# A change to a kernel

A Trainium2 kernel in raw Bass. Each change is traced through the code before it is run; then its result is given, and at the end why.

## The inputs

From the reference program:

~~~python
kernel_name = 'mk_xattn_ffn_d1_seqx_r4_c53b2c'
~~~

The reference program's inputs, by name, type and shape:

~~~text
x: float32 [4, 512, 512]
ctx_512: float32 [4, 512, 128]
L0_xattn_Wq: float32 [128, 128]
L0_xattn_Wk: float32 [128, 128]
L0_xattn_gamma_raw: float32 []
L0_ffn_w_gate: float32 [2048, 512]
L0_ffn_w_up: float32 [2048, 512]
L0_ffn_w_down: float32 [512, 2048]
~~~

## The kernel

This version passes the check below.

~~~python
from contextlib import ExitStack
import concourse.bass as bass
from concourse import mybir
P = 128
F32 = mybir.dt.float32
BF16 = mybir.dt.bfloat16
I32 = mybir.dt.int32
I8 = mybir.dt.int8
ALU = mybir.AluOpType
ACT = mybir.ActivationFunctionType
AX = mybir.AxisListType
RMAX = bass.bass_isa.ReduceOp.max
MAGIC = 12582912.0
BIG = 3.0e38
HEADS, TOP_K_RATIO = 4, 0.3
LN_EPS, RMS_EPS, Q_EPS = 1e-5, 1e-6, 1e-5
def build(nc, x, ctx_h, Wq, Wk, gamma_raw, w_gate, w_up, w_down, out):
    B, N, D = x.shape
    DM = ctx_h.shape[2]
    F = w_gate.shape[0]
    NT = N // P
    KD = D // P
    NU = F // 512
    KF = F // P
    TILES = B * NT
    GROUP = 2048
    K_TOP = max(1, int(N * TOP_K_RATIO))
    SIM_SCALE = 1.0 / (float(DM // HEADS) ** 0.5 * HEADS)
    AIM = K_TOP - 4.5
    START_Z = 0.525
    STEPS = (1 / 170, 1 / 250, 1 / 250, 1 / 500)
    LAST_STEP = 20
    LEAD = 6
    BISECTIONS = 300
    assert NT == 4 and DM == P and NU == 4 and N == D == 512
    with ExitStack() as stack:
        def sb(name, shape, dt=F32):
            return stack.enter_context(nc.sbuf_tensor(name, shape, dt))
        def ps(name, shape, dt=F32):
            return stack.enter_context(nc.psum_tensor(name, shape, dt))
        def sem(name):
            return stack.enter_context(nc.semaphore(name))
        X = sb("X", [P, B, NT, D])
        C = sb("C", [P, B, NT, DM])
        WgT = sb("WgT", [P, F // P, KD, P], BF16)
        WuT = sb("WuT", [P, F // P, KD, P], BF16)
        WdT = sb("WdT", [P, KF, D], BF16)
        identf = sb("identf", [P, P])
        onesf = sb("onesf", [P, P])
        wqk = sb("wqk", [P, 2, DM])
        M = sb("M", [P, DM])
        iota8 = sb("iota8", [P, 8])
        halfc = sb("halfc", [P, 8])
        gam = sb("gam", [P, 8])
        wsum = sb("wsum", [P, 3, 4])
        wm = sb("wm", [P, 3])
        ws = sb("ws", [P, 3])
        S0 = sb("S0", [P, 4 * GROUP])
        S1 = sb("S1", [P, 4 * GROUP])
        wq_b = sb("wq_b", [P, 2, GROUP], BF16)
        S0b = S0[:, :].bitcast(BF16)
        hq = S0b[:, 0:2 * F].rearrange("p (a f) -> p a f", a=2)
        hqT = S0b[:, 2 * F:4 * F].rearrange("p (a k m) -> p a k m", a=2, k=KF)
        junk_w = WdT[:, :, :].rearrange("p k d -> p (k d)").rearrange("p (g f) -> p g f", g=4)
        h = S1[:, 0:2 * F].rearrange("p (a f) -> p a f", a=2)
        yh = S1[:, 2 * F:3 * F]
        sg = S1[:, 3 * F:3 * F + 1024].rearrange("p (a f) -> p a f", a=2)
        junk_a = S1[:, 3 * F + 1024:4 * F].bitcast(I8).rearrange("p (a f) -> p a f", a=4)
        hT = sb("hT", [P, N])
        GT = sb("GT", [P, N])
        sim = sb("sim", [P, NT, N])
        xc = sb("xc", [P, NT, N])
        sig_a = sb("sig_a", [P, NT, N])
        sig_b = wq_b[:, :, :].rearrange("p a f -> p (a f)").bitcast(F32).rearrange("p (t n) -> p t n", t=NT)
        SIG = [sig_a, sig_a, sig_b, sig_a]
        mask = sb("mask", [P, N])
        below = sb("below", [P, N])
        junk_s = sb("junk_s", [P, NT, N], I8)
        qx = sb("qx", [P, NT, D], BF16)
        xqT = sb("xqT", [P, NT, KD, P], BF16)
        bnx = sb("bnx", [P, NT, 6])
        mvx = sb("mvx", [P, NT, 2])
        bns = sb("bns", [P, NT, 6])
        mvs = sb("mvs", [P, NT, 2])
        lnc = sb("lnc", [P, 4, NT])
        srch = sb("srch", [P, 8, NT])
        sd, nthr, thr_t, cs, c_fin, idx, thr, ptmp = (srch[:, k, :] for k in range(8))
        m8 = sb("m8", [P, NT, 8])
        pick = sb("pick", [P, NT, 8])
        miss = sb("miss", [P, 2])
        flag = sb("flag", [P, 2])
        brk = sb("brk", [P, 8])
        xs = sb("xs", [P, 12, NT])
        sumx, nmean, ssx, amx, var_x, rr, m_x, dx, inv_x, qsx, su_x = (xs[:, k, :] for k in range(11))
        gsc = sb("gsc", [P, 2, NT])
        usc = sb("usc", [P, 2, NT])
        su2 = sb("su2", [P, 2, NT])
        ssh = sb("ssh", [P, 4, 2])
        am4 = sb("am4", [P, 4, NU])
        amh = sb("amh", [P, 4])
        hsc = sb("hsc", [P, 8])
        qh = sb("qh", [P, 4])
        dh = sb("dh", [P, 4])
        G = [ps(f"G{k}", [P, 512]) for k in range(2)]
        U = [ps(f"U{k}", [P, 512]) for k in range(2)]
        DN = ps("DN", [P, 512])
        AT = ps("AT", [P, 512])
        SIM = ps("SIM", [P, 512])
        TR = ps("TR", [P, 512])
        TRB = [TR, AT]
        s_small = sem("s_small")
        s_ctx = sem("s_ctx")
        s_xin = [sem(f"s_xin{k}") for k in range(B)]
        s_win = [[sem(f"s_win{w}_{g}") for g in range(4)] for w in range(3)]
        s_const = sem("s_const")
        s_wabs = sem("s_wabs")
        s_wtot = sem("s_wtot")
        s_wscale = sem("s_wscale")
        s_wy_act = sem("s_wy_act")
        s_wy_pool = sem("s_wy_pool")
        dve_step = sem("dve_step")
        s_wq = sem("s_wq")
        s_wtg = [sem(f"s_wtg{k}") for k in range(2)]
        s_m = sem("s_m")
        s_msb = sem("s_msb")
        s_gam = sem("s_gam")
        s_gamc = sem("s_gamc")
        ctxT_psum = sem("ctxT_psum")
        hT_ready = sem("hT_ready")
        gt_psum = sem("gt_psum")
        GT_ready = sem("GT_ready")
        sim_psum = sem("sim_psum")
        sim_ready = sem("sim_ready")
        sig_ready = sem("sig_ready")
        xstat = sem("xstat")
        simstat = sem("simstat")
        thr_act = sem("thr_act")
        thr_dve = sem("thr_dve")
        cnt_act = sem("cnt_act")
        miss_ready = sem("miss_ready")
        flag_ready = sem("flag_ready")
        a_ready = sem("a_ready")
        w_ready = sem("w_ready")
        aT_psum = sem("aT_psum")
        x1_ready = sem("x1_ready")
        xc_ready = sem("xc_ready")
        ssx_ready = sem("ssx_ready")
        amx_ready = sem("amx_ready")
        rr_ready = sem("rr_ready")
        qsx_ready = sem("qsx_ready")
        xcoef = sem("xcoef")
        yx_ready = sem("yx_ready")
        qx_ready = sem("qx_ready")
        xqT_ready = [sem(f"xqT_ready{k}") for k in range(NT)]
        g_psum = sem("g_psum")
        u_psum = sem("u_psum")
        silu_done = sem("silu_done")
        mul_done = sem("mul_done")
        ssh_ready = sem("ssh_ready")
        amh_ready = sem("amh_ready")
        hcoef = sem("hcoef")
        yh_ready = sem("yh_ready")
        hq_ready = sem("hq_ready")
        hqT_ready = [sem(f"hqT_ready{k}") for k in range(2)]
        down_psum = sem("down_psum")
        final_done = sem("final_done")
        s_out = sem("s_out")
        W_ORDER = [(0, 2, 1, 3), (2, 3, 0, 1), (0, 1, 2, 3)]
        STAGE = [S0, S1, S0]
        block = stack.enter_context(nc.Block())
        def attention_slot(attn, slot):
            for a in range(1, B):
                k = slot + LEAD - NU * NT * (a - 1)
                if 0 <= k <= LAST_STEP:
                    attn(a, k)
        @block.sync
        def _(sp):
            sp.dma_start(C[:, :, :, :], ctx_h.rearrange("b (t p) d -> p b t d", p=P)).then_inc(s_ctx, 16)
            sp.dma_start(wqk[:, 0, :], Wq).then_inc(s_small, 16)
            sp.dma_start(wqk[:, 1, :], Wk).then_inc(s_small, 16)
            sp.dma_start(gam[:, 0:1], gamma_raw.to_broadcast([P, 1])).then_inc(s_small, 16)
            sp.dma_start(X[:, 0], x[0].rearrange("(t p) d -> p t d", p=P)).then_inc(s_xin[0], 16)
            for w, src in ((0, w_gate), (1, w_up)):
                for g in range(4):
                    sp.dma_start(STAGE[w][:, g * GROUP:(g + 1) * GROUP].rearrange("p (c d) -> p c d", d=D),
                                 src[g * 512:(g + 1) * 512, :].rearrange("(c p) d -> p c d", p=P)
                                 ).then_inc(s_win[w][g], 16)
            for k in range(1, B):
                sp.dma_start(X[:, k], x[k].rearrange("(t p) d -> p t d", p=P)).then_inc(s_xin[k], 16)
            def w_transposes(w, dst):
                for m, g in enumerate(W_ORDER[w]):
                    n = 4 * w + m
                    sp.wait_ge(s_wq, n + 1)
                    if n >= 1:
                        sp.wait_ge(s_wtg[(n - 1) % 2], 16 * ((n - 1) // 2 + 1))
                    if w < 2:
                        o = dst[:, 4 * g:4 * g + 4].rearrange("p c k m -> p (c k) m")
                    else:
                        o = dst[:, :, g * P:(g + 1) * P]
                    sp.dma_start_transpose(o, wq_b[:, n % 2, :]).then_inc(s_wtg[n % 2], 16)
                    if w == 0:
                        sp.dma_start(S0[:, g * GROUP:(g + 1) * GROUP],
                                     w_down[g * P:(g + 1) * P, :]).then_inc(s_win[2][g], 16)
            def xq(a):
                for j in range(NT):
                    sp.wait_ge(qx_ready, NT * a + j + 1)
                    if a:
                        sp.wait_ge(u_psum, NU * (NT * (a - 1) + j + 1))
                    sp.dma_start_transpose(xqT[:, j], qx[:, j, :]).then_inc(xqT_ready[j], 16)
            def store(i):
                sp.wait_ge(final_done, i + 1)
                b, t = divmod(i, NT)
                sp.dma_start(out[b, t * P:(t + 1) * P, :], X[:, b, t, :]).then_inc(s_out, 16)
            w_transposes(0, WgT)
            w_transposes(1, WuT)
            xq(0)
            w_transposes(2, WdT)
            for i in range(TILES):
                if i % NT == NT - 2 and i + 2 < TILES:
                    xq(i // NT + 1)
                sp.wait_ge(hq_ready, i + 1)
                if i >= 2:
                    sp.wait_ge(down_psum, i - 1)
                sp.dma_start_transpose(hqT[:, i % 2], hq[:, i % 2, :]).then_inc(hqT_ready[i % 2], 16)
                if i >= 3:
                    store(i - 3)
            store(TILES - 3)
            store(TILES - 2)
            store(TILES - 1)
            sp.wait_ge(s_out, 16 * TILES)
        @block.tensor
        def _(pe):
            def pre(a):
                if a >= 2:
                    pe.wait_ge(x1_ready, NT * (a - 1))
                for j in range(NT):
                    last = nc.tensor.transpose(AT[:, j * P:(j + 1) * P], C[:, a, j, :], identf[:, :])
                last.then_inc(ctxT_psum, 1)
            def pre_g(a):
                pe.wait_ge(hT_ready, a + 1)
                nc.tensor.matmul(AT[:, :], M[:, :], hT[:, :], start=True, stop=True).then_inc(gt_psum, 1)
            def sims(a, js):
                for j in js:
                    if j == 0:
                        pe.wait_ge(GT_ready, a + 1)
                    if NT * a + j:
                        pe.wait_ge(sim_ready, NT * a + j)
                    nc.tensor.matmul(SIM[:, :], GT[:, j * P:(j + 1) * P], hT[:, :],
                                     start=True, stop=True).then_inc(sim_psum, 1)
            def a_transposes(a, js):
                pe.wait_ge(a_ready, NT * a + NT)
                for j in js:
                    if j == 1 and a + 1 < B:
                        pe.wait_ge(GT_ready, a + 2)
                    if NT * a + j >= 2:
                        pe.wait_ge(x1_ready, NT * a + j - 1)
                    for s in range(NT):
                        last = nc.tensor.transpose(TRB[j % 2][:, s * P:(s + 1) * P], SIG[a][:, s, j * P:(j + 1) * P],
                                                   identf[:, :])
                    last.then_inc(aT_psum, 1)
            def attn_mid(a, k):
                if k in (1, 2):
                    sims(a, (2 * k - 1,))
            def attn(a, k):
                if k in (0, 1):
                    sims(a, (2 * k,))
                elif k == 9 and a + 1 < B:
                    pre(a + 1)
                elif k == 11 and a + 1 < B:
                    pre_g(a + 1)
                elif k in (16, 17):
                    a_transposes(a, (2 * (k - 16), 2 * (k - 16) + 1))
            def gate_up(i, n):
                b, t = divmod(i, NT)
                u = NU * i + n
                if n == 0:
                    pe.wait_ge(xqT_ready[t], 16 * (b + 1))
                if u >= 2:
                    pe.wait_ge(silu_done, u - 1)
                for k in range(KD):
                    last = nc.tensor.matmul(G[u % 2][:, :], xqT[:, t, k, :], WgT[:, 4 * n:4 * n + 4, k, :],
                                            start=(k == 0), stop=(k == KD - 1))
                last.then_inc(g_psum, 1)
                attention_slot(attn_mid, u)
                if u >= 2:
                    pe.wait_ge(mul_done, u - 1)
                for k in range(KD):
                    last = nc.tensor.matmul(U[u % 2][:, :], xqT[:, t, k, :], WuT[:, 4 * n:4 * n + 4, k, :],
                                            start=(k == 0), stop=(k == KD - 1))
                last.then_inc(u_psum, 1)
            def down(i):
                pe.wait_ge(hqT_ready[i % 2], 16 * (i // 2 + 1))
                if i:
                    pe.wait_ge(final_done, i)
                for k in range(KF):
                    last = nc.tensor.matmul(DN[:, :], hqT[:, i % 2, k, :], WdT[:, k, :],
                                            start=(k == 0), stop=(k == KF - 1))
                last.then_inc(down_psum, 1)
            pe.wait_ge(s_small, 48)
            pe.wait_ge(s_const, 5)
            nc.tensor.matmul(TR[:, 0:DM], wqk[:, 0, :], wqk[:, 1, :], start=True, stop=True).then_inc(s_m, 1)
            pe.wait_ge(s_ctx, 16)
            pre(0)
            pe.wait_ge(s_msb, 1)
            pre_g(0)
            sims(0, range(NT))
            def w_total(w):
                pe.wait_ge(s_wabs, 4 * (w + 1))
                if w:
                    pe.wait_ge(s_wscale, w)
                nc.tensor.matmul(DN[:, 0:4], onesf[:, :], wsum[:, w, :], start=True, stop=True).then_inc(s_wtot, 1)
            w_total(0)
            w_total(1)
            attn(0, 9)
            attn(0, 11)
            attn(0, 16)
            attn(0, 17)
            sims(1, range(NT))
            w_total(2)
            pe.wait_ge(s_wtg[0], 16 * 4)
            pe.wait_ge(s_wtg[1], 16 * 4)
            for i in range(TILES):
                for n in range(NU):
                    gate_up(i, n)
                    if n == 3 and i >= 2:
                        if i == 2:
                            pe.wait_ge(s_wtg[0], 16 * 6)
                            pe.wait_ge(s_wtg[1], 16 * 6)
                        down(i - 2)
                    attention_slot(attn, NU * i + n)
            down(TILES - 2)
            down(TILES - 1)
        @block.scalar
        def _(act):
            A = nc.scalar.activation
            def evac_hT(a):
                act.wait_ge(ctxT_psum, a + 1)
                A(hT[:, :], AT[:, :], ACT.Copy).then_inc(hT_ready, 1)
            def evac_GT(a):
                act.wait_ge(gt_psum, a + 1)
                A(GT[:, :], AT[:, :], ACT.Copy).then_inc(GT_ready, 1)
            def sims(a, js):
                for j in js:
                    act.wait_ge(sim_psum, NT * a + j + 1)
                    if j == 0 and a in (1, 3):
                        act.wait_ge(aT_psum, NT * min(a, 2))
                        act.wait_ge(w_ready, NT * min(a, 2))
                    if j == 0 and a == 2:
                        act.wait_ge(s_wtg[0], 16 * 6)
                        act.wait_ge(s_wtg[1], 16 * 6)
                    A(sim[:, j, :], SIM[:, :], ACT.Copy)
                    A(SIG[a][:, j, :], SIM[:, :], ACT.Tanh, scale=0.5).then_inc(sim_ready, 1)
            def counts(a, r):
                act.wait_ge(thr_act, 4 * a + r + 1)
                for j in range(NT):
                    A(junk_s[:, j, :], sim[:, j, :], ACT.Sign, bias=nthr[:, j:j + 1],
                      accum_out=cs[:, j:j + 1]).then_inc(cnt_act, 1)
            def x_squares(a):
                for j in range(NT):
                    act.wait_ge(xc_ready, NT * a + j + 1)
                    A(junk_s[:, j, :], xc[:, j, :], ACT.Square, accum_out=ssx[:, j:j + 1]).then_inc(ssx_ready, 1)
            def attn(a, k):
                if k in (1, 2):
                    sims(a, (2 * k - 2, 2 * k - 1))
                elif k in (4, 6, 8):
                    counts(a, (k - 4) // 2)
                elif k == 10:
                    if a + 1 < B:
                        evac_hT(a + 1)
                    counts(a, 3)
                elif k == 12 and a + 1 < B:
                    evac_GT(a + 1)
                elif k == 18:
                    x_squares(a)
            def silu(i, n):
                b, t = divmod(i, NT)
                u = NU * i + n
                act.wait_ge(g_psum, u + 1)
                if n == 0:
                    act.wait_ge(xcoef, b + 1)
                if u >= 2:
                    act.wait_ge(mul_done, u - 1)
                A(sg[:, u % 2, :], G[u % 2][:, :], ACT.Silu, scale=gsc[:, b % 2, t:t + 1]).then_inc(silu_done, 1)
            def squares(i, half):
                act.wait_ge(mul_done, NU * i + 2 * half + 2)
                if i >= 4 and half == 0:
                    act.wait_ge(hcoef, i - 3)
                A(junk_a[:, 2 * (i % 2) + half, :], h[:, i % 2, half * 1024:(half + 1) * 1024], ACT.Square,
                  accum_out=ssh[:, i % 4, half:half + 1]).then_inc(ssh_ready, 1)
            def scale_h(i):
                act.wait_ge(hcoef, i + 1)
                if i:
                    act.wait_ge(hq_ready, i)
                A(yh, h[:, i % 2, :], ACT.Identity, bias=halfc[:, 3:4],
                  scale=qh[:, i % 4:i % 4 + 1]).then_inc(yh_ready, 1)
            def w_abs(w, groups):
                for g in groups:
                    act.wait_ge(s_win[w][g], 16)
                    A(junk_w[:, g, :], STAGE[w][:, g * GROUP:(g + 1) * GROUP], ACT.Abs,
                      accum_out=wsum[:, w, g:g + 1]).then_inc(s_wabs, 1)
            def w_scale(w, groups):
                act.wait_ge(s_wscale, w + 1)
                for g in groups:
                    seg = STAGE[w][:, g * GROUP:(g + 1) * GROUP]
                    A(seg, seg, ACT.Identity, bias=halfc[:, 3:4], scale=ws[:, w:w + 1]).then_inc(s_wy_act, 1)
            act.wait_ge(s_small, 48)
            A(gam[:, 1:2], gam[:, 0:1], ACT.Tanh, scale=0.5).then_inc(s_gam, 1)
            act.wait_ge(s_m, 1)
            A(M[:, :], TR[:, 0:DM], ACT.Copy, scale=SIM_SCALE).then_inc(s_msb, 1)
            evac_hT(0)
            evac_GT(0)
            attn(0, 1)
            attn(0, 2)
            act.wait_ge(s_const, 5)
            attn(0, 4)
            w_abs(0, (0, 1))
            attn(0, 6)
            w_scale(0, (0,))
            attn(0, 8)
            w_scale(0, (1,))
            w_abs(1, (0,))
            counts(0, 3)
            w_abs(1, (1,))
            w_scale(1, (0, 1))
            evac_hT(1)
            attn(0, 12)
            w_abs(2, (0, 1))
            attn(0, 18)
            w_abs(2, (2, 3))
            attn(1, 1)
            attn(1, 2)
            attn(1, 4)
            for i in range(TILES):
                for n in range(NU):
                    silu(i, n)
                    if n == 1 and i:
                        squares(i - 1, 1)
                    if n == 3:
                        squares(i, 0)
                        if i:
                            scale_h(i - 1)
                    attention_slot(attn, NU * i + n)
            squares(TILES - 1, 1)
            scale_h(TILES - 1)
        @block.vector
        def _(dve):
            V = nc.vector
            def sim_stats(a, js):
                for j in js:
                    dve.wait_ge(sim_ready, NT * a + j + 1)
                    V.bn_stats(bns[:, j, :], sim[:, j, :])
                dve.drain()
                for j in js:
                    last = V.bn_aggr(mvs[:, j, :], bns[:, j, :])
                last.then_inc(simstat, 1)
            def x_stats(a, js):
                if js[0] == 0:
                    dve.wait_ge(s_xin[a], 16)
                for j in js:
                    V.bn_stats(bnx[:, j, :], X[:, a, j, :])
                dve.drain()
                for j in js:
                    last = V.bn_aggr(mvx[:, j, :], bnx[:, j, :])
                last.then_inc(xstat, 1)
            chain = [0]
            def mark(ins):
                ins.then_inc(dve_step, 1)
                chain[0] += 1
                return chain[0]
            def rank_count(j, t_col):
                return mark(V.tensor_scalar(mask[:, :], sim[:, j, :], t_col, None, ALU.is_ge, ALU.add,
                                            accum_out=c_fin[:, j:j + 1]))
            def rank_below(j):
                return mark(V.scalar_tensor_tensor(below[:, :], mask[:, :], -BIG, sim[:, j, :], ALU.mult, ALU.add))
            def rank_max(j):
                return mark(V.max(m8[:, j, :], below[:, :]))
            def rank(a, j, between):
                if j == 0:
                    dve.wait_ge(thr_dve, a + 1)
                n = rank_count(j, thr_t[:, j:j + 1])
                between()
                dve.wait_ge(dve_step, n)
                n = rank_below(j)
                dve.wait_ge(dve_step, n)
                rank_max(j)
            def note_misses(a):
                V.tensor_scalar(idx, c_fin, AIM, None, ALU.subtract)
                dve.drain()
                V.tensor_reduce(miss[:, 0:1], idx, AX.X, ALU.max, apply_absolute_value=True)
                dve.drain()
                V.tensor_scalar(miss[:, 1:2], miss[:, 0:1], 4.0, None, ALU.is_gt).then_inc(miss_ready, 1)
            def threshold(a):
                V.tensor_scalar(idx, c_fin, -1.0, float(K_TOP - 1), ALU.mult, ALU.add)
                dve.drain()
                V.tensor_scalar(idx, idx, 0.0, 7.0, ALU.max, ALU.min)
                dve.drain()
                for j in range(NT):
                    V.scalar_tensor_tensor(pick[:, j, :], iota8[:, :], idx[:, j:j + 1], m8[:, j, :],
                                           ALU.is_equal, ALU.mult)
                dve.drain()
                V.tensor_reduce(thr, pick[:, :, :], AX.X, ALU.add)
                dve.drain()
            def masked(a):
                for j in range(NT):
                    dve.wait_ge(sig_ready, NT * a + j + 1)
                    V.scalar_tensor_tensor(SIG[a][:, j, :], sim[:, j, :], thr[:, j:j + 1], SIG[a][:, j, :],
                                           ALU.is_ge, ALU.mult).then_inc(a_ready, 1)
            def x1(a, js):
                for j in js:
                    dve.wait_ge(w_ready, NT * a + j + 1)
                    dve.wait_ge(aT_psum, NT * a + j + 1)
                    V.scalar_tensor_tensor(X[:, a, j, :], TRB[j % 2][:, :], 1.0, X[:, a, j, :], ALU.mult, ALU.add,
                                           accum_out=sumx[:, j:j + 1]).then_inc(x1_ready, 1)
            def x_absmax(a, js):
                for j in js:
                    dve.wait_ge(xc_ready, NT * a + j + 1)
                    V.tensor_reduce(amx[:, j:j + 1], xc[:, j, :], AX.X, ALU.max, apply_absolute_value=True)
                dve.drain()
            def x_coef(a):
                dve.wait_ge(rr_ready, a + 1)
                V.tensor_tensor(m_x, rr, amx, ALU.mult)
                dve.drain()
                V.tensor_scalar(dx, m_x, Q_EPS, 1.0 / 127.0, ALU.max, ALU.mult)
                dve.drain()
                V.reciprocal(inv_x, dx)
                dve.drain()
                V.tensor_tensor(qsx, rr, inv_x, ALU.mult).then_inc(qsx_ready, 1)
                V.tensor_scalar(gsc[:, a % 2, :], dx, wm[:, 0:1], None, ALU.mult)
                V.tensor_scalar(usc[:, a % 2, :], dx, wm[:, 1:2], None, ALU.mult)
                dve.drain()
                V.scalar_tensor_tensor(su2[:, a % 2, :], usc[:, a % 2, :], 1.0 / F, usc[:, a % 2, :],
                                       ALU.mult, ALU.mult).then_inc(xcoef, 1)
            def attn(a, k, between=None):
                if k in (2, 3):
                    sim_stats(a, (2 * k - 4, 2 * k - 3))
                elif k in (5, 6):
                    x_stats(a, (2 * k - 10, 2 * k - 9))
                elif k in (11, 12, 13, 14):
                    rank(a, k - 11, between or (lambda: None))
                    if k == 14:
                        dve.drain()
                        note_misses(a)
                elif k == 15:
                    general_path(a)
                    threshold(a)
                    masked(a)
                elif k == 16:
                    x1(a, (0, 1))
                elif k == 17:
                    x1(a, (2, 3))
                    x_absmax(a, (0, 1))
                elif k == 18:
                    x_absmax(a, (2, 3))
                elif k == 19:
                    x_coef(a)
            def general_path(a):
                dve.wait_ge(flag_ready, a + 1)
                missed = dve.value_load(flag[0:1, 0:1].bitcast(I32))
                lo, hi, mid, c, up, dl, dr = (brk[:, k:k + 1] for k in range(7))
                with dve.If(missed != 0):
                    for j in range(NT):
                        V.tensor_reduce(lo, sim[:, j, :], AX.X, ALU.min)
                        V.tensor_reduce(hi, sim[:, j, :], AX.X, ALU.max)
                        V.tensor_reduce(dl, sim[:, j, :], AX.X, ALU.max, apply_absolute_value=True)
                        dve.drain()
                        V.tensor_scalar(dl, dl, 1e-6, 1e-37, ALU.mult, ALU.add)
                        dve.drain()
                        V.tensor_tensor(hi, dl, hi, ALU.add)
                        dve.drain()
                        with dve.Fori(0, BISECTIONS):
                            V.tensor_scalar(dl, lo, 0.5, None, ALU.mult)
                            dve.drain()
                            V.scalar_tensor_tensor(mid, hi, 0.5, dl, ALU.mult, ALU.add)
                            dve.drain()
                            V.tensor_scalar(mask[:, :], sim[:, j, :], mid, None, ALU.is_ge, ALU.add, accum_out=c)
                            dve.drain()
                            V.tensor_scalar(up, c, float(K_TOP), None, ALU.is_ge)
                            V.tensor_scalar(dr, c, float(K_TOP), None, ALU.is_lt)
                            dve.drain()
                            V.copy_predicated(lo, up.bitcast(I32), mid)
                            V.copy_predicated(hi, dr.bitcast(I32), mid)
                            dve.drain()
                        V.tensor_scalar(mask[:, :], sim[:, j, :], hi, None, ALU.is_ge, ALU.add,
                                        accum_out=c_fin[:, j:j + 1])
                        dve.drain()
                        V.scalar_tensor_tensor(below[:, :], mask[:, :], -BIG, sim[:, j, :], ALU.mult, ALU.add)
                        dve.drain()
                        V.max(m8[:, j, :], below[:, :])
                        dve.drain()
            def mul(i, n):
                u = NU * i + n
                dve.wait_ge(silu_done, u + 1)
                dve.wait_ge(u_psum, u + 1)
                if n == 0 and i >= 2:
                    dve.wait_ge(yh_ready, i - 1)
                V.tensor_tensor(h[:, i % 2, n * 512:(n + 1) * 512], U[u % 2][:, :], sg[:, u % 2, :],
                                ALU.mult).then_inc(mul_done, 1)
            def h_absmax(i, n):
                dve.wait_ge(mul_done, NU * i + n + 1)
                V.tensor_reduce(am4[:, i % 4, n:n + 1], h[:, i % 2, n * 512:(n + 1) * 512], AX.X, ALU.max,
                                apply_absolute_value=True)
                if n == NU - 1:
                    dve.drain()
                    V.tensor_reduce(amh[:, i % 4:i % 4 + 1], am4[:, i % 4, :], AX.X, ALU.max).then_inc(amh_ready, 1)
            def final(i):
                b, t = divmod(i, NT)
                dve.wait_ge(down_psum, i + 1)
                dve.wait_ge(hcoef, i + 1)
                V.scalar_tensor_tensor(X[:, b, t, :], DN[:, :], dh[:, i % 4:i % 4 + 1], X[:, b, t, :],
                                       ALU.mult, ALU.add).then_inc(final_done, 1)
            def w_scale(w):
                dve.wait_ge(s_wtot, w + 1)
                V.tensor_reduce(wm[:, w:w + 1], DN[:, 0:4], AX.X, ALU.add)
                dve.drain()
                V.tensor_scalar(wm[:, w:w + 1], wm[:, w:w + 1], 1.0 / (F * D), Q_EPS, ALU.mult, ALU.max)
                dve.drain()
                V.reciprocal(ws[:, w:w + 1], wm[:, w:w + 1]).then_inc(s_wscale, 1)
            w_done = [0]
            def w_abs(w, groups):
                for g in groups:
                    dve.wait_ge(s_win[w][g], 16)
                    V.tensor_reduce(wsum[:, w, g:g + 1], STAGE[w][:, g * GROUP:(g + 1) * GROUP], AX.X, ALU.add,
                                    apply_absolute_value=True).then_inc(s_wabs, 1)
            def w_quant(w, groups):
                for g in groups:
                    n = w_done[0]
                    w_done[0] += 1
                    if w < 2 and g < 2:
                        dve.wait_ge(s_wy_act, 2 * w + g + 1)
                    else:
                        dve.wait_ge(s_wy_pool, (2 * w + g - 1) if w < 2 else (4 + g + 1))
                    if n >= 2:
                        dve.wait_ge(s_wtg[n % 2], 16 * (n // 2))
                    V.tensor_scalar(wq_b[:, n % 2, :], STAGE[w][:, g * GROUP:(g + 1) * GROUP], -MAGIC, 1.0,
                                    ALU.add, ALU.min)
                    dve.drain()
                    V.tensor_scalar(wq_b[:, n % 2, :], wq_b[:, n % 2, :], -1.0, None, ALU.max).then_inc(s_wq, 1)
            attn(0, 2)
            attn(0, 3)
            attn(0, 5)
            attn(0, 6)
            w_abs(0, (2, 3))
            w_scale(0)
            w_quant(0, (0, 2, 1, 3))
            w_abs(1, (2, 3))
            for k in (11, 12, 13):
                attn(0, k)
            w_scale(1)
            attn(0, 14)
            w_quant(1, (2,))
            attn(0, 15)
            w_quant(1, (3, 0))
            attn(0, 16)
            attn(0, 17)
            w_quant(1, (1,))
            attn(0, 18)
            attn(0, 19)
            attn(1, 2)
            attn(1, 3)
            attn(1, 5)
            w_scale(2)
            for i in range(TILES):
                for n in range(NU):
                    u = NU * i + n
                    mul(i, n)
                    before = (lambda: h_absmax((u - 1) // NU, (u - 1) % NU)) if u else (lambda: None)
                    ranked = any(11 <= u + LEAD - NU * NT * (a - 1) < 15 for a in range(1, B))
                    if not ranked:
                        before()
                    if n == 0 and i >= 3:
                        final(i - 3)
                    attention_slot(lambda a, k: attn(a, k, before), u)
                    if u < 4:
                        w_quant(2, (u,))
            h_absmax(TILES - 1, NU - 1)
            final(TILES - 3)
            final(TILES - 2)
            final(TILES - 1)
        @block.gpsimd
        def _(pool):
            G_ = nc.gpsimd
            rsq, root, recip = halfc[:, 0:1], halfc[:, 1:2], halfc[:, 2:3]
            def bc(col, n):
                return col.to_broadcast([P, n])
            G_.memset(identf[:, :], 0.0)
            G_.memset(onesf[:, :], 1.0).then_inc(s_const, 1)
            for k, v in enumerate((-0.5, 0.5, -1.0, MAGIC)):
                G_.memset(halfc[:, k:k + 1], v)
            for k in range(8):
                G_.memset(iota8[:, k:k + 1], float(k))
            pool.drain()
            G_.affine_select(out=identf[:, :], in_=identf[:, :], compare_op=ALU.not_equal, fill=1.0,
                             base=0, pattern=[[-1, P]], channel_multiplier=1).then_inc(s_const, 4)
            pool.wait_ge(s_gam, 1)
            G_.tensor_scalar(gam[:, 2:3], gam[:, 1:2], 0.125, 0.125, ALU.mult, ALU.add)
            G_.tensor_scalar(gam[:, 3:4], gam[:, 1:2], -0.5, 0.5, ALU.mult, ALU.add)
            pool.drain()
            def sigmoids(a, js):
                for j in js:
                    pool.wait_ge(sim_ready, NT * a + j + 1)
                    G_.tensor_scalar(SIG[a][:, j, :], SIG[a][:, j, :], gam[:, 2:3], gam[:, 2:3],
                                     ALU.mult, ALU.add).then_inc(sig_ready, 1)
            def first_threshold(a):
                pool.wait_ge(simstat, 2 * a + 2)
                G_.tensor_tensor(sd, mvs[:, :, 1], bc(root, NT), ALU.pow)
                pool.drain()
                G_.tensor_scalar(ptmp, sd, -START_Z, 0.0, ALU.mult, ALU.add)
                pool.drain()
                G_.tensor_tensor(nthr, ptmp, mvs[:, :, 0], ALU.subtract).then_inc(thr_act, 1)
            def update(a, r):
                pool.wait_ge(cnt_act, NT * (4 * a + r) + NT)
                g = STEPS[r] / 2
                G_.tensor_scalar(ptmp, cs, N - 2 * AIM, g, ALU.add, ALU.mult)
                pool.drain()
                G_.tensor_tensor(ptmp, ptmp, sd, ALU.mult)
                pool.drain()
                last = G_.tensor_tensor(nthr, nthr, ptmp, ALU.subtract)
                if r < 3:
                    last.then_inc(thr_act, 1)
                else:
                    pool.drain()
                    G_.tensor_scalar(thr_t, nthr, -1.0, 0.0, ALU.mult, ALU.add).then_inc(thr_dve, 1)
            def ln_coef(a):
                pool.wait_ge(xstat, 2 * a + 2)
                G_.tensor_scalar(lnc[:, 3, :], mvx[:, :, 1], LN_EPS, 1.0, ALU.add, ALU.mult)
                pool.drain()
                G_.tensor_tensor(lnc[:, 0, :], lnc[:, 3, :], bc(rsq, NT), ALU.pow)
                pool.drain()
                G_.tensor_scalar(lnc[:, 3, :], lnc[:, 0, :], gam[:, 3:4], 0.0, ALU.mult, ALU.add)
                pool.drain()
                G_.tensor_scalar(lnc[:, 1, :], lnc[:, 3, :], 1.0, 1.0, ALU.mult, ALU.add)
                G_.tensor_tensor(lnc[:, 2, :], lnc[:, 3, :], mvx[:, :, 0], ALU.mult)
                pool.drain()
                G_.tensor_scalar(lnc[:, 2, :], lnc[:, 2, :], -1.0, 0.0, ALU.mult, ALU.add)
                pool.drain()
            def lnx(a, js):
                for j in js:
                    G_.tensor_scalar(X[:, a, j, :], X[:, a, j, :], lnc[:, 1, j:j + 1], lnc[:, 2, j:j + 1],
                                     ALU.mult, ALU.add)
            def add_a(a):
                pool.drain()
                for j in range(NT):
                    pool.wait_ge(a_ready, NT * a + j + 1)
                    G_.tensor_tensor(X[:, a, j, :], X[:, a, j, :], SIG[a][:, j, :], ALU.add).then_inc(w_ready, 1)
            def centre(a, js):
                for j in js:
                    pool.wait_ge(x1_ready, NT * a + j + 1)
                    G_.tensor_scalar(nmean[:, j:j + 1], sumx[:, j:j + 1], -1.0 / D, 0.0, ALU.mult, ALU.add)
                    pool.drain()
                    G_.tensor_scalar(xc[:, j, :], X[:, a, j, :], nmean[:, j:j + 1], 1.0,
                                     ALU.add, ALU.mult).then_inc(xc_ready, 1)
            def x_rr(a):
                pool.wait_ge(ssx_ready, NT * a + NT)
                G_.tensor_scalar(var_x, ssx, (1.0 + RMS_EPS) / D, LN_EPS * RMS_EPS, ALU.mult, ALU.add)
                pool.drain()
                G_.tensor_tensor(rr, var_x, bc(rsq, NT), ALU.pow).then_inc(rr_ready, 1)
            def x_round(a):
                pool.wait_ge(qsx_ready, a + 1)
                for j in range(NT):
                    G_.tensor_scalar(xc[:, j, :], xc[:, j, :], qsx[:, j:j + 1], MAGIC, ALU.mult, ALU.add)
                    pool.drain()
                    if a:
                        pool.wait_ge(xqT_ready[j], 16 * a)
                    G_.tensor_scalar(qx[:, j, :], xc[:, j, :], -MAGIC, 1.0, ALU.add, ALU.mult).then_inc(qx_ready, 1)
            def any_miss(a):
                pool.wait_ge(miss_ready, a + 1)
                G_.partition_all_reduce(flag[:, 0:1], miss[:, 1:2], P, RMAX).then_inc(flag_ready, 1)
            def attn(a, k):
                if k == 2:
                    sigmoids(a, (0, 1))
                elif k == 3:
                    sigmoids(a, (2, 3))
                    first_threshold(a)
                elif k in (4, 6, 8, 10):
                    update(a, (k - 4) // 2)
                elif k == 7:
                    ln_coef(a)
                elif k in (9, 11):
                    lnx(a, (k - 9, k - 8))
                elif k == 14:
                    any_miss(a)
                elif k == 15:
                    add_a(a)
                elif k == 16:
                    centre(a, (0, 1))
                elif k == 17:
                    centre(a, (2, 3))
                elif k == 18:
                    x_rr(a)
                elif k == 19:
                    x_round(a)
            def h_coef(i):
                b, t = divmod(i, NT)
                c = i % 4
                su, su2f = usc[:, b % 2, t:t + 1], su2[:, b % 2, t:t + 1]
                v0, v1, r, sr, m, inv = (hsc[:, n:n + 1] for n in range(6))
                if t == 0:
                    pool.wait_ge(xcoef, b + 1)
                pool.wait_ge(ssh_ready, 2 * i + 2)
                G_.tensor_scalar(v0, ssh[:, c, 0:1], su2f, RMS_EPS, ALU.mult, ALU.add)
                pool.drain()
                G_.tensor_scalar(v1, ssh[:, c, 1:2], su2f, v0, ALU.mult, ALU.add)
                pool.drain()
                G_.tensor_tensor(r, v1, rsq, ALU.pow)
                pool.drain()
                G_.tensor_tensor(sr, r, su, ALU.mult)
                pool.drain()
                pool.wait_ge(amh_ready, i + 1)
                G_.tensor_scalar(m, amh[:, c:c + 1], sr, Q_EPS, ALU.mult, ALU.max)
                pool.drain()
                G_.tensor_tensor(inv, m, recip, ALU.pow)
                if i >= 4:
                    pool.wait_ge(final_done, i - 3)
                G_.tensor_scalar(dh[:, c:c + 1], m, 1.0 / 127.0, wm[:, 2:3], ALU.mult, ALU.mult)
                pool.drain()
                G_.tensor_scalar(qh[:, c:c + 1], inv, sr, 127.0, ALU.mult, ALU.mult).then_inc(hcoef, 1)
            def h_round(i):
                pool.wait_ge(yh_ready, i + 1)
                if i >= 2:
                    pool.wait_ge(hqT_ready[i % 2], 16 * (i // 2))
                G_.tensor_scalar(hq[:, i % 2, :], yh, -MAGIC, 1.0, ALU.add, ALU.mult).then_inc(hq_ready, 1)
            def w_scale(w, groups):
                pool.wait_ge(s_wscale, w + 1)
                for g in groups:
                    seg = STAGE[w][:, g * GROUP:(g + 1) * GROUP]
                    G_.tensor_scalar(seg, seg, ws[:, w:w + 1], MAGIC, ALU.mult, ALU.add).then_inc(s_wy_pool, 1)
            attn(0, 2)
            attn(0, 3)
            attn(0, 4)
            w_scale(0, (2,))
            attn(0, 6)
            w_scale(0, (3,))
            attn(0, 7)
            attn(0, 8)
            attn(0, 9)
            attn(0, 10)
            attn(0, 11)
            w_scale(1, (2,))
            attn(0, 14)
            w_scale(1, (3,))
            for k in (15, 16, 17, 18, 19):
                attn(0, k)
            attn(1, 2)
            attn(1, 3)
            attn(1, 4)
            w_scale(2, range(4))
            for i in range(TILES):
                for n in range(NU):
                    if n == 0 and i >= 2:
                        if i == 2:
                            pool.wait_ge(s_wq, 12)
                        h_round(i - 2)
                    if n == 2 and i:
                        h_coef(i - 1)
                    attention_slot(attn, NU * i + n)
            h_round(TILES - 2)
            h_coef(TILES - 1)
            h_round(TILES - 1)
_INS = ["x", "ctx_512", "L0_xattn_Wq", "L0_xattn_Wk", "L0_xattn_gamma_raw", "L0_ffn_w_gate", "L0_ffn_w_up",
        "L0_ffn_w_down"]
def kernel(**inputs):
    import numpy as _np
    import concourse.bacc as _bacc
    from concourse import mybir as _mybir
    from concourse.bass_utils import run_bass_kernel_spmd as _run
    nc = _bacc.Bacc("TRN2", target_bir_lowering=False, num_devices=1)
    arrays, args = {}, []
    for name in _INS:
        a = _np.ascontiguousarray(inputs[name])
        if a.ndim == 0:
            a = a.reshape(1, 1)
        arrays[f"in_{name}"] = a
        args.append(nc.dram_tensor(f"in_{name}", a.shape, _mybir.dt.from_np(a.dtype), kind="ExternalInput").ap())
    shape = arrays["in_x"].shape
    args.append(nc.dram_tensor("out_0", shape, _mybir.dt.float32, kind="ExternalOutput").ap())
    build(nc, *args)
    r = _run(nc, [arrays], core_ids=[0])
    return r.results[0]["out_0"]
~~~

## The check

Each version is built for the chip and then run in the instruction-level simulator with its race detector on. The run must end, and the outputs must be finite and agree with the reference within bounds. A version can fail by a data race, a semaphore race, a deadlock, NaN or inf, wrong values, a read of memory that it has not written, or a refusal by the build. The simulator fills memory that was never written with NaN and refuses most reads of bytes that still belong to an earlier tile.

## Change 1, to the kernel above

~~~diff
--- before.py
+++ after.py
@@ -29,8 +29,8 @@
     AIM = K_TOP - 4.5
     START_Z = 0.525
     STEPS = (1 / 170, 1 / 250, 1 / 250, 1 / 500)
-    LAST_STEP = 20
-    LEAD = 6
+    LAST_STEP = 24
+    LEAD = 9
     BISECTIONS = 300
     assert NT == 4 and DM == P and NU == 4 and N == D == 512
     with ExitStack() as stack:
@@ -222,9 +222,8 @@
                 if i >= 2:
                     sp.wait_ge(down_psum, i - 1)
                 sp.dma_start_transpose(hqT[:, i % 2], hq[:, i % 2, :]).then_inc(hqT_ready[i % 2], 16)
-                if i >= 3:
-                    store(i - 3)
-            store(TILES - 3)
+                if i >= 2:
+                    store(i - 2)
             store(TILES - 2)
             store(TILES - 1)
             sp.wait_ge(s_out, 16 * TILES)
@@ -268,8 +267,8 @@
                     pre(a + 1)
                 elif k == 11 and a + 1 < B:
                     pre_g(a + 1)
-                elif k in (16, 17):
-                    a_transposes(a, (2 * (k - 16), 2 * (k - 16) + 1))
+                elif k in (18, 19):
+                    a_transposes(a, (2 * k - 36, 2 * k - 35))
             def gate_up(i, n):
                 b, t = divmod(i, NT)
                 u = NU * i + n
@@ -313,8 +312,8 @@
             w_total(1)
             attn(0, 9)
             attn(0, 11)
-            attn(0, 16)
-            attn(0, 17)
+            attn(0, 18)
+            attn(0, 19)
             sims(1, range(NT))
             w_total(2)
             pe.wait_ge(s_wtg[0], 16 * 4)
@@ -322,7 +321,7 @@
             for i in range(TILES):
                 for n in range(NU):
                     gate_up(i, n)
-                    if n == 3 and i >= 2:
+                    if n == 1 and i >= 2:
                         if i == 2:
                             pe.wait_ge(s_wtg[0], 16 * 6)
                             pe.wait_ge(s_wtg[1], 16 * 6)
@@ -342,6 +341,8 @@
             def sims(a, js):
                 for j in js:
                     act.wait_ge(sim_psum, NT * a + j + 1)
+                    if a:
+                        act.wait_ge(a_ready, NT * (a - 1) + j + 1)
                     if j == 0 and a in (1, 3):
                         act.wait_ge(aT_psum, NT * min(a, 2))
                         act.wait_ge(w_ready, NT * min(a, 2))
@@ -359,18 +360,19 @@
                 for j in range(NT):
                     act.wait_ge(xc_ready, NT * a + j + 1)
                     A(junk_s[:, j, :], xc[:, j, :], ACT.Square, accum_out=ssx[:, j:j + 1]).then_inc(ssx_ready, 1)
+            def attn_first(a, k):
+                if k in (1, 2):
+                    sims(a, (2 * k - 2,))
+                elif k == 10 and a + 1 < B:
+                    evac_hT(a + 1)
+                elif k == 12 and a + 1 < B:
+                    evac_GT(a + 1)
             def attn(a, k):
                 if k in (1, 2):
-                    sims(a, (2 * k - 2, 2 * k - 1))
-                elif k in (4, 6, 8):
+                    sims(a, (2 * k - 1,))
+                elif k in (4, 6, 8, 10):
                     counts(a, (k - 4) // 2)
-                elif k == 10:
-                    if a + 1 < B:
-                        evac_hT(a + 1)
-                    counts(a, 3)
-                elif k == 12 and a + 1 < B:
-                    evac_GT(a + 1)
-                elif k == 18:
+                elif k == 21:
                     x_squares(a)
             def silu(i, n):
                 b, t = divmod(i, NT)
@@ -409,33 +411,34 @@
             A(M[:, :], TR[:, 0:DM], ACT.Copy, scale=SIM_SCALE).then_inc(s_msb, 1)
             evac_hT(0)
             evac_GT(0)
-            attn(0, 1)
-            attn(0, 2)
+            sims(0, range(NT))
             act.wait_ge(s_const, 5)
-            attn(0, 4)
+            counts(0, 0)
             w_abs(0, (0, 1))
-            attn(0, 6)
+            counts(0, 1)
             w_scale(0, (0,))
-            attn(0, 8)
+            counts(0, 2)
             w_scale(0, (1,))
             w_abs(1, (0,))
             counts(0, 3)
             w_abs(1, (1,))
             w_scale(1, (0, 1))
             evac_hT(1)
-            attn(0, 12)
+            evac_GT(1)
             w_abs(2, (0, 1))
-            attn(0, 18)
+            sims(1, range(NT))
+            x_squares(0)
+            counts(1, 0)
             w_abs(2, (2, 3))
-            attn(1, 1)
-            attn(1, 2)
-            attn(1, 4)
+            counts(1, 1)
+            counts(1, 2)
             for i in range(TILES):
                 for n in range(NU):
+                    attention_slot(attn_first, NU * i + n)
                     silu(i, n)
-                    if n == 1 and i:
+                    if n == 0 and i:
                         squares(i - 1, 1)
-                    if n == 3:
+                    if n == 2:
                         squares(i, 0)
                         if i:
                             scale_h(i - 1)
@@ -500,8 +503,8 @@
                 dve.drain()
                 V.tensor_reduce(thr, pick[:, :, :], AX.X, ALU.add)
                 dve.drain()
-            def masked(a):
-                for j in range(NT):
+            def masked(a, js):
+                for j in js:
                     dve.wait_ge(sig_ready, NT * a + j + 1)
                     V.scalar_tensor_tensor(SIG[a][:, j, :], sim[:, j, :], thr[:, j:j + 1], SIG[a][:, j, :],
                                            ALU.is_ge, ALU.mult).then_inc(a_ready, 1)
@@ -540,18 +543,17 @@
                     if k == 14:
                         dve.drain()
                         note_misses(a)
-                elif k == 15:
+                elif k == 16:
                     general_path(a)
                     threshold(a)
-                    masked(a)
-                elif k == 16:
-                    x1(a, (0, 1))
+                    masked(a, (0, 1))
                 elif k == 17:
-                    x1(a, (2, 3))
-                    x_absmax(a, (0, 1))
-                elif k == 18:
-                    x_absmax(a, (2, 3))
-                elif k == 19:
+                    masked(a, (2, 3))
+                elif k in (19, 20):
+                    x1(a, (2 * k - 38, 2 * k - 37))
+                elif k in (21, 22):
+                    x_absmax(a, (2 * k - 42, 2 * k - 41))
+                elif k == 23:
                     x_coef(a)
             def general_path(a):
                 dve.wait_ge(flag_ready, a + 1)
@@ -648,17 +650,18 @@
             w_scale(1)
             attn(0, 14)
             w_quant(1, (2,))
-            attn(0, 15)
-            w_quant(1, (3, 0))
             attn(0, 16)
             attn(0, 17)
+            w_quant(1, (3, 0))
+            attn(0, 19)
+            attn(0, 20)
             w_quant(1, (1,))
-            attn(0, 18)
-            attn(0, 19)
-            attn(1, 2)
-            attn(1, 3)
-            attn(1, 5)
+            attn(0, 21)
+            attn(0, 22)
+            attn(0, 23)
             w_scale(2)
+            for k in (2, 3, 5, 6):
+                attn(1, k)
             for i in range(TILES):
                 for n in range(NU):
                     u = NU * i + n
@@ -667,13 +670,12 @@
                     ranked = any(11 <= u + LEAD - NU * NT * (a - 1) < 15 for a in range(1, B))
                     if not ranked:
                         before()
-                    if n == 0 and i >= 3:
-                        final(i - 3)
+                    if n == 2 and i >= 2:
+                        final(i - 2)
                     attention_slot(lambda a, k: attn(a, k, before), u)
                     if u < 4:
                         w_quant(2, (u,))
             h_absmax(TILES - 1, NU - 1)
-            final(TILES - 3)
             final(TILES - 2)
             final(TILES - 1)
         @block.gpsimd
@@ -737,9 +739,9 @@
                 for j in js:
                     G_.tensor_scalar(X[:, a, j, :], X[:, a, j, :], lnc[:, 1, j:j + 1], lnc[:, 2, j:j + 1],
                                      ALU.mult, ALU.add)
-            def add_a(a):
-                pool.drain()
-                for j in range(NT):
+            def add_a(a, js):
+                pool.drain()
+                for j in js:
                     pool.wait_ge(a_ready, NT * a + j + 1)
                     G_.tensor_tensor(X[:, a, j, :], X[:, a, j, :], SIG[a][:, j, :], ALU.add).then_inc(w_ready, 1)
             def centre(a, js):
@@ -754,9 +756,9 @@
                 G_.tensor_scalar(var_x, ssx, (1.0 + RMS_EPS) / D, LN_EPS * RMS_EPS, ALU.mult, ALU.add)
                 pool.drain()
                 G_.tensor_tensor(rr, var_x, bc(rsq, NT), ALU.pow).then_inc(rr_ready, 1)
-            def x_round(a):
+            def x_round(a, js):
                 pool.wait_ge(qsx_ready, a + 1)
-                for j in range(NT):
+                for j in js:
                     G_.tensor_scalar(xc[:, j, :], xc[:, j, :], qsx[:, j:j + 1], MAGIC, ALU.mult, ALU.add)
                     pool.drain()
                     if a:
@@ -779,16 +781,14 @@
                     lnx(a, (k - 9, k - 8))
                 elif k == 14:
                     any_miss(a)
-                elif k == 15:
-                    add_a(a)
-                elif k == 16:
-                    centre(a, (0, 1))
-                elif k == 17:
-                    centre(a, (2, 3))
-                elif k == 18:
+                elif k in (16, 17):
+                    add_a(a, (2 * k - 32, 2 * k - 31))
+                elif k in (19, 20):
+                    centre(a, (2 * k - 38, 2 * k - 37))
+                elif k == 22:
                     x_rr(a)
-                elif k == 19:
-                    x_round(a)
+                elif k in (23, 24):
+                    x_round(a, (2 * k - 46, 2 * k - 45))
             def h_coef(i):
                 b, t = divmod(i, NT)
                 c = i % 4
@@ -838,22 +838,25 @@
             w_scale(1, (2,))
             attn(0, 14)
             w_scale(1, (3,))
-            for k in (15, 16, 17, 18, 19):
+            for k in (16, 17, 19, 20, 22, 23, 24):
                 attn(0, k)
             attn(1, 2)
             attn(1, 3)
             attn(1, 4)
-            w_scale(2, range(4))
+            w_scale(2, (0, 1))
+            attn(1, 6)
+            w_scale(2, (2, 3))
+            attn(1, 7)
+            attn(1, 8)
             for i in range(TILES):
                 for n in range(NU):
-                    if n == 0 and i >= 2:
-                        if i == 2:
+                    if n == 1 and i:
+                        h_coef(i - 1)
+                    if n == 3 and i:
+                        if i == 1:
                             pool.wait_ge(s_wq, 12)
-                        h_round(i - 2)
-                    if n == 2 and i:
-                        h_coef(i - 1)
+                        h_round(i - 1)
                     attention_slot(attn, NU * i + n)
-            h_round(TILES - 2)
             h_coef(TILES - 1)
             h_round(TILES - 1)
 _INS = ["x", "ctx_512", "L0_xattn_Wq", "L0_xattn_Wk", "L0_xattn_gamma_raw", "L0_ffn_w_gate", "L0_ffn_w_up",
~~~

### Trace

1. Diff inventory.
- LAST_STEP goes from 20 to 24 and LEAD from 6 to 9: `attention_slot` now gives k = u + 9 - 16(a-1).
- SP: stores lag by 2 tiles, on `final_done`.
- PE: `a_transposes` moves to k 18/19 (banks TR, AT); `down(i-2)` moves to n==1 (bank DN).
- ACT: `sims` gains an `a_ready` wait; `attn_first` is split off; `x_squares` moves to k 21; `squares` and `scale_h` move to n 0 and 2. The preamble is reordered: `sims(1)`, `x_squares(0)` and `counts(1,0)` now stand before `w_abs(2, (2, 3))`.
- DVE: `masked` is split over k 16/17, `x1` over 19/20, `x_absmax` over 21/22; `x_coef` is at 23. `w_scale(2)` now stands before `attn(1, 2)`, `attn(1, 3)`, `attn(1, 5)` and the added `attn(1, 6)`. `final(i-2)` is at n==2.
- Pool: `add_a` and `x_round` take js; new k values; preamble gains `attn(1, 6)`, `attn(1, 7)`, `attn(1, 8)`; `h_coef(i-1)` is at n 1 and `h_round(i-1)` at n 3.

2. Slot coverage. For a=1, u=0 gives k=9 and u=15 gives k=24. For a=2, u=7 gives k=0 and u=31 gives k=24. The preambles must therefore supply k 0 to 8 of a=1. PE has `sims(1, range(NT))`. ACT has sims and counts 0, 1, 2. DVE has 2, 3, 5, 6. Pool has 2, 3, 4, 6, 7, 8. No step is missing or doubled; count 3 arrives at k=10, u=1.

3. `sim` overwrite. Can `sims(1)` on ACT overwrite `sim[:, j]` while `masked(0)` reads it? The new `act.wait_ge(a_ready, NT * (a - 1) + j + 1)` gives 1..4 for a=1, one per masked block on the in-order DVE. Rank and stats reads of that block come earlier on DVE. The sig_a overwrite is held by `aT_psum` 4 and `w_ready` 4. This closes.

4. Preamble up to that point. PE runs `attn(0, 9)`, `attn(0, 11)`, then `a_transposes(0)`. It needs `a_ready` 4, which DVE `attn(0, 16)` and `attn(0, 17)` provide, and for j=1 `GT_ready` 2, which ACT `evac_GT(1)` provides. That evacuation precedes `w_abs(2, (0, 1))`. Pool adds at 16/17, giving `w_ready` 4. DVE `attn(0, 19)` and `attn(0, 20)` give `x1_ready` 4. Between them, `w_quant(1, (3, 0))` needs `s_wy_pool` 4 (two from weight 0, two from weight 1, all issued before Pool step 16) and `s_wy_act` 3 from ACT's `w_scale(1, (0, 1))`. These are all reachable.

5. ACT then runs `sims(1)` with PE's four SIM matmuls: `sim_ready` reaches 8. `x_squares(0)` waits `xc_ready` 1..4 from Pool's centre steps, then gives `ssx_ready` 4. Pool `x_rr(0)` posts `rr_ready` 1, DVE `attn(0, 23)` posts `qsx_ready` 1 and `xcoef` 1, and Pool `x_round(0)` proceeds. Nothing blocks yet.

6. Next on ACT is `counts(1, 0)`, with `act.wait_ge(thr_act, 4 * a + r + 1)` = 5. Who raises `thr_act` to 5? For a=0, `first_threshold` gives 1 and `update` r 0, 1, 2 give 3, in all 4; r=3 posts `thr_dve` instead. The fifth must be `first_threshold(1)` in Pool's `attn(1, 3)`.

7. That function starts with `pool.wait_ge(simstat, 2 * a + 2)` = 4. `sim_stats` posts one `simstat` per call. DVE `attn(0, 2)` and `attn(0, 3)` give 2; the third and fourth come only from `attn(1, 2)` and `attn(1, 3)`.

8. Where does DVE stand? The changed order is `attn(0, 23)`, `w_scale(2)`, then `for k in (2, 3, 5, 6): attn(1, k)`. `w_scale(2)` begins with `dve.wait_ge(s_wtot, w + 1)` = 3. The third `s_wtot` comes from PE `w_total(2)`, whose `pe.wait_ge(s_wabs, 4 * (w + 1))` asks for 12.

9. Count of `s_wabs`. Weight 0: ACT groups 0, 1 and DVE groups 2, 3 give 4. Weight 1: ACT 0, then 1, and DVE 2, 3 give 4. Weight 2: all four come from ACT. `w_abs(2, (0, 1))` is before `sims(1)`, so the value is 10. The last two belong to `w_abs(2, (2, 3))`, placed after `counts(1, 0)`.

10. The cycle is closed: ACT at `thr_act` 5 (value 4) waits for Pool; Pool at `simstat` 4 (value 2) waits for DVE; DVE at `s_wtot` 3 (value 2) waits for PE; PE at `s_wabs` 12 (value 10) waits for ACT. Could ACT go around its own wait? ACT is strict FIFO in the Trainium skill's "ScalarE: Activation LUTs" companion facts on queues ("PSUM — Partial Sum Buffer" says ScalarE, VectorE and GpSimdE queues are strict FIFO), and each wait stands in its engine's own stream, so no later instruction supplies the increment. No other increment of these four semaphores exists. In the old order DVE ran `attn(1, 2)` and `attn(1, 3)` before `w_scale(2)`, and ACT ran all of `w_abs(2)` before any a=1 count, so the cycle was absent.

11. Could a race come first? `cs` is rewritten only after the wait that never passes. `w_abs(2)` writes junk into WdT, whose transposes need `s_wq` beyond 8, hence `w_scale(2)`. `x1(0)` waits both `w_ready` and `aT_psum` before touching X and TR/AT. The split `add_a(0)` drains Pool before each pair, after `lnx`. DN is read by DVE for weight 1 before PE's `w_total(2)`, guarded by `s_wscale` 2. No unordered pair appears in the executed preamble.

12. Remaining loop places, briefly. `down(i-2)` at n==1 of tile i needs `hq_ready` i-1, posted by `h_round(i-2)` at n==3 of tile i-1. `final(i-2)` at n==2 follows that down, and `store(i-2)` waits for it. ACT `scale_h(i-1)` at n==2 needs `h_coef(i-1)` at Pool n==1. No further obstacle shows there, but the loop is never entered by PE, ACT or DVE.

13. Weighing. Steps 6 to 10 give a four-engine wait cycle fixed by program order and exact counts, independent of timing and data, in the preamble before any output is stored. The forecast is a deadlock.

Verdict before the run: it deadlocks (chance of passing: 2 in 100).

### Result

The version deadlocked.

~~~text
DeadlockException: Deadlock detected!
simulate(): machine quiescent with 20 timeline(s) still parked — deadlock:
  Core 0: DVE waits for PE, PE waits for ACT, ACT waits for PL, PL waits for DVE.
  The program has branches, so an instruction said to be still to come may never run.
  Core 0: DVE is stuck at I-2196 (TensorReduce, kernel.py:615): s_wtot (Sem120) is 2 and must be >= 3. PE I
~~~

## Trying a fix

Steps 6 to 10 of the trace found this fault. The message's I-2196 is the `V.tensor_reduce` of DVE's `w_scale(2)`, with `s_wtot` at 2 against 3, and its DVE, PE, ACT, PL ring is step 10's cycle, with PL being Pool.

~~~diff
--- before.py
+++ after.py
@@ -429,6 +429,6 @@
             sims(1, range(NT))
             x_squares(0)
+            w_abs(2, (2, 3))
             counts(1, 0)
-            w_abs(2, (2, 3))
             counts(1, 1)
             counts(1, 2)
~~~

The last two `s_wabs` increments now precede ACT's wait for `thr_act` 5, so PE reaches 12, DVE leaves `w_scale(2)` and posts `simstat` 4, and Pool posts the fifth `thr_act`. `w_abs(2, (2, 3))` needs only weight loads that SP has issued, and WdT is not transposed into before `s_wq` 9. The risk is the loop, which was never entered; its counts and buffer reuse appear ordered, so a pass is likely. Chance of passing: 90 in 100.

The patched version failed with a data race.

~~~text
RaceCondition: Single-core race (core 0)
WRITE(junk_s) without proper synchronization with prior op WRITE(junk_s) which is Activation instruction #100, but this WRITE is only synchronized with Activation instructions through #99.
Prior Instruction I-1529 : ACT Activation wait:S[thr_act]>=9 out=[dt.int8@junk_s_set:[[2048, 128], [1, 512]], dt.float32@srch_set+12:[[32, 128], [1, 1]]] in=[dt.float32@sim_set:[[2048, 128], [1, 512]], dt.float32@srch_set+4:[[32, 128], [1, 1]], 1, 0] func=ActivationFunctionType.Sign  update:S[cnt_act]++1
Current Instruction I-1540 : ACT Activation wait:S[xc_ready]>=5 out=[dt.int8@junk_s_set:[[2048, 128], [1, 512]], dt.float32@xs_set+8:[[48, 128], [1, 1]]] in=[dt.float32@xc_set:[[2048, 128], [1, 512]], 0, 1, 0] func=ActivationFunctionType.Square  update:S[ssx_ready]++1
~~~

### A second try, on top of the first

The deadlock is gone and a race that it hid now shows. I-1529 waits for `thr_act` 9, so it is `counts(2, 0)` at u=11; I-1540 waits for `xc_ready` 5, so it is `x_squares(1)` at u=12. Both write `junk_s[:, 0, :]`. Pool posts the xc counts in `centre(1, ...)`, at u=10 and 11, ahead of its `cnt_act` wait in `update(2, 0)`. With `LEAD = 9` and `k == 21` the squares moved between two counts. The next pair has the same slip: `counts(2, 1)` needs `thr_act` 10, posted before `x_rr(1)` waits for the squares. Waits would be needed on both sides, at each such batch. Separate junk removes both; `C[:, 0]` has exactly 2048 bytes per partition and is last read by `pre(0)`, before ACT passes `ctxT_psum` 1.

~~~diff
--- before.py
+++ after.py
@@ -77,4 +77,5 @@
         below = sb("below", [P, N])
         junk_s = sb("junk_s", [P, NT, N], I8)
+        junk_x = C[:, 0, :, :].rearrange("p t d -> p (t d)").bitcast(I8).rearrange("p (t n) -> p t n", t=NT)
         qx = sb("qx", [P, NT, D], BF16)
         xqT = sb("xqT", [P, NT, KD, P], BF16)
@@ -360,5 +361,5 @@
                 for j in range(NT):
                     act.wait_ge(xc_ready, NT * a + j + 1)
-                    A(junk_s[:, j, :], xc[:, j, :], ACT.Square, accum_out=ssx[:, j:j + 1]).then_inc(ssx_ready, 1)
+                    A(junk_x[:, j, :], xc[:, j, :], ACT.Square, accum_out=ssx[:, j:j + 1]).then_inc(ssx_ready, 1)
             def attn_first(a, k):
                 if k in (1, 2):
~~~

Counts and squares no longer share bytes. Successive squares are ordered by `ssx_ready` 4(a+1), Pool's `x_rr(a)` and the next batch's `xc_ready`; successive counts by `cnt_act` and `thr_act`. No new SBUF is allocated and later `pre` calls read only C[:, 1] onward. The view could be refused, though `sig_b` is built alike, and a later loop race may still be hidden. A pass is likely. Chance of passing: 84 in 100.

The patched version passed the check.

The pass confirms that the loop also runs without a reported race; no chip ran the patched version. The patch cures both faults. It gives up `counts(1, 0)` ahead of `w_abs(2, (2, 3))` and the scratch shared by counts and squares, but adds no wait. No run tested the second try's hunks without the moved call. The first forecast's "buffer reuse appear ordered" was false for `junk_s`; no further place to mend shows.

## Why change 1 failed

Each engine's stream meets its waits in order, as the code places them, so a post that stands behind its own engine's blocked wait never comes. Before the change ACT finished `w_abs(2, (2, 3))` ahead of `attn(1, 4)`, and DVE ran `attn(1, 2)` and `attn(1, 3)` ahead of `w_scale(2)`. Either order breaks the ring.

The second fault follows another rule, which the race report applies: two ACT writes to the same bytes need a wait that shows the first one finished, or an explicit drain between them, and standing in one stream is not enough. In the old loop `x_squares(1)` at k 18 and `counts(2, 0)` at k 4 fell at u=12 and u=14. The squares came first, and Pool's `x_rr(1)` waited for them before `first_threshold(2)` let the count start.

A chip would hang on the ring too (not run); the Trainium skill's "Debugging Trainium Hangs" lists unsatisfiable semaphore waits as a cause. No instruction reads `junk_s`, so the outputs do not depend on which of its writes lands last.

The trace in hindsight. The forecast was right. Step 10 decided it, from the counts in steps 6 to 9.

Step 11 is false in "`cs` is rewritten only after the wait that never passes": `counts(0, 1)` to `counts(0, 3)` rewrite it earlier, each behind a `thr_act` that `update` posts after its `cnt_act` wait and its read of `cs`. Step 10's "companion facts" credit is muddled; the strict FIFO statement is on the PSUM page.

Step 12's "No further obstacle shows there" did not hold. It followed tiles, stores and coefficients but skipped `junk_s`, where the first try's run found a race. The places that it names stand: the patched version passed with them unchanged.

To carry over. When preamble calls are reordered on several engines, list for each blocked wait the engine that must post it and what that engine now waits for first. Count increments such as `s_wabs` only up to the blocked call. Then recheck the loop's shared scratch, such as `junk_s`: when steps of two batches change places, each write needs a wait that covers the earlier write to the same bytes, even on one engine such as ACT (where an explicit drain between the two serves too), or bytes of its own.
